# A change to a kernel

A Trainium2 kernel in Tile for eight cores. Each change is traced through the code before it is run; then its result is given, and at the end why.

## The inputs

From the reference program:

~~~python
kernel_name = 'mk_hybrid_d1_jaxref_r8_f1d7cb'
~~~

The reference program's inputs, by name, type and shape, before any split over the cores:

~~~text
L0_attn_a_hidden_states: bfloat16 [1, 2048, 256]
L0_attn_a_Wq: bfloat16 [256, 384]
L0_attn_a_Wk: bfloat16 [256, 384]
L0_attn_a_Wv: bfloat16 [256, 384]
L0_attn_a_Wa: bfloat16 [256, 6]
L0_attn_a_Wb: bfloat16 [256, 6]
L0_attn_a_Wg: bfloat16 [256, 384]
L0_attn_a_Wo: bfloat16 [384, 256]
L0_attn_a_conv_q: bfloat16 [384, 4]
L0_attn_a_conv_k: bfloat16 [384, 4]
L0_attn_a_conv_v: bfloat16 [384, 4]
L0_attn_a_rms_w: bfloat16 [64]
L0_attn_b_Wq: bfloat16 [256, 256]
L0_attn_b_Wkv: bfloat16 [256, 64]
L0_attn_b_Wk: bfloat16 [64, 256]
L0_attn_b_Wv: bfloat16 [64, 256]
L0_attn_b_Wo: bfloat16 [256, 256]
L0_ffn_gate_up_proj: bfloat16 [8, 352, 256]
L0_ffn_down_proj: bfloat16 [8, 256, 176]
L0_ffn_router_w: bfloat16 [8, 256]
~~~

## The kernel

This version passes the check below.

~~~python
import math
import ml_dtypes
import numpy as np
import concourse.bass as bass
from concourse import mybir
BF = mybir.dt.bfloat16
F32 = mybir.dt.float32
ALU = mybir.AluOpType
ACTF = mybir.ActivationFunctionType
ALL = ("core_a", "core_b", "hbm")
NC8 = [list(range(8))]
A, B, FF = "L0_attn_a_", "L0_attn_b_", "L0_ffn_"
NWARM = 19
MAGIC = 1.5 * 2.0**23
EPS = 1e-5
def input_shard_spec():
    return {
        A + "hidden_states": (None, ALL, None),
        FF + "gate_up_proj": (ALL, None, None),
        FF + "down_proj": (None, ALL, None),
    }
def _tables():
    bf = ml_dtypes.bfloat16
    p = np.arange(128)
    cb = np.zeros((128, 128 + 128 + 128 + 272 + 512), np.float32)
    cb[:, 0:128] = np.eye(128)
    cb[:, 128:256] = (p[:, None] // 32 == p[None, :] // 32)
    cb[:, 256:384] = (p[:, None] // 16 == p[None, :] // 16)
    vb = np.zeros((128, 2, 8, 17))
    vb[p[:, None], :, (p // 16)[:, None], :] = 1.0
    cb[:, 384:656] = vb.reshape(128, 272)
    k = p[:, None]
    q = p[None, :]
    Bm = (q >= k).astype(np.float32)
    Am = (k > q).astype(np.float32)
    cb[:, 656:1168] = np.concatenate([Bm, Bm, Am, Am], 1)
    cf = np.zeros((128, 20), np.float32)
    invf = 1.0 / 10000.0 ** (np.arange(0, 64, 2) / 64.0)
    ip = invf[p % 32] / (2 * math.pi)
    cf[:, 0] = -ip
    cf[:, 1] = ip
    cf[:, 2] = 0.5
    cf[:, 3] = 0.5
    cf[:, 4] = -0.5
    cf[:, 5] = math.pi / 2
    cf[:, 6] = (p // 16) % 2 == 0
    cf[:, 7] = (p // 16) % 2 == 1
    cf[:, 8:16] = -2e-6 * np.arange(8)
    cf[:, 16] = EPS
    cf[:, 17] = MAGIC
    pc = np.zeros((8, 128, 1 + 32 + 32), np.float32)
    for r in range(8):
        pc[r, :, 0] = float(r > 0)
        na = np.array([1.0 if c >= r else 0.0 for c in range(8)])
        pc[r, :, 1:33] = np.tile(na, 4)
        pc[r, :, 33:65] = np.tile(1 - na, 4)
    pm = np.zeros((8, 128, 256), np.float32)
    for r in range(8):
        if r > 0:
            pm[r] = 1.0
        else:
            pm[r, :, 128:256] = (k % 16) <= q
    return cb.astype(bf), cf, pc.reshape(8 * 128, 65), pm.astype(bf).reshape(8 * 128, 256)
def kernel(tc, ins, outs, stage=4):
    nc = tc.nc
    out = outs[0]
    cbn, cfn, pcn, pmn = _tables()
    cb_d, cf_d = nc.inline_tensor(cbn, name="tab_bf"), nc.inline_tensor(cfn, name="tab_f")
    pc_d, pm_d = nc.inline_tensor(pcn, name="tab_core"), nc.inline_tensor(pmn, name="tab_mask")
    hs = ins[A + "hidden_states"]
    V, S, G, T = nc.vector, nc.scalar, nc.gpsimd, nc.tensor
    TO = (1, 0)
    with tc.sbuf_pool(name="w", bufs=1) as W, tc.psum_pool(name="ps", bufs=1) as PS:
        def sb(name, shape, dt=BF, **kw):
            return W.tile(shape, dt, name=name, **kw)
        def big(name, shape, dt=F32):
            return PS.tile(shape, dt, name=name, tag="big", bufs=2, padded_shape=None)
        rg = [sb("rg%d" % t, [128, 8, 256]) for t in range(2)]
        rc = sb("rc", [96, 8, 6], F32)
        guT = sb("guT", [128, 8, 2, 352])
        dnT = sb("dnT", [128, 8, 11, 32])
        rl1 = sb("rl1", [64, 8, 128])
        rxh = sb("rxh", [4, 8, 256])
        rlp = sb("rlp", [64, 8, 16])
        rfl = sb("rfl", [128, 8, 2], F32)
        cnt = sb("cnt", [128, 2], F32)
        def ld(eng, name, shape, src, dt=BF):
            t = sb(name, shape, dt)
            eng.dma_start(out=t[:], in_=src)
            return t
        wz = sb("wz", [128, 256])
        V.memset(wz[:], 1.0)
        def tset(n, after=None):
            name = {6: "natural_log_exp_and_others", 18: "silu_and_others"}[n]
            if after is None:
                S.preload_act_table_set(name)
            else:
                with tc.issue_after(after.ins):
                    S.preload_act_table_set(name)
        def warm(n, src=None, tag="y"):
            src = wz[:] if src is None else src
            kk = src.shape[0]
            pw = PS.tile([128, 256], F32, name="pw", tag=tag, bufs=2)
            for _ in range(n):
                T.matmul(pw[:], wz[0:kk, 0:128], src, start=True, stop=True)
        x0a = sb("x0a", [128, 2, 256])
        x0 = [x0a[:, t, :] for t in range(2)]
        SY = nc.sync
        wab_n = sb("wabn", [128, 2, 2, 6])
        cv = sb("cv", [96, 2, 4, 4])
        SY.dma_start(out=x0a[:], in_=hs[0].rearrange("(t p) d -> p t d", p=128))
        cf = ld(S, "cf", [128, 20], cf_d[:, :], F32)
        tset(6)
        SY.dma_start(out=wab_n[:, 0], in_=ins[A + "Wa"].rearrange("(k p) n -> p k n", p=128))
        SY.dma_start(out=wab_n[:, 1], in_=ins[A + "Wb"].rearrange("(k p) n -> p k n", p=128))
        cba = ld(SY, "cba", [128, 384], cb_d[:, 0:384])
        SY.dma_start(out=cv[:, :, 1, :], in_=ins[A + "conv_k"].rearrange("(th p e) j -> e p th j", p=96, e=2)[0])
        SY.dma_start(out=cv[:, :, 0, :], in_=ins[A + "conv_q"].rearrange("(th p e) j -> e p th j", p=96, e=2)[0])
        wk = ld(SY, "wk", [128, 2, 384], ins[A + "Wk"].rearrange("(k p) n -> p k n", p=128))
        wq = ld(SY, "wq", [128, 2, 384], ins[A + "Wq"].rearrange("(k p) n -> p k n", p=128))
        SY.dma_start(out=cv[:, :, 2:4, :], in_=ins[A + "conv_v"].rearrange("(th p e) j -> p th e j", p=96, e=2))
        wv = ld(SY, "wv", [128, 2, 384], ins[A + "Wv"].rearrange("(k p) n -> p k n", p=128))
        spid = nc.sync.partition_id()
        pc = ld(SY, "pc", [128, 65], pc_d[bass.ds(spid * 128, 128), :], F32)
        gun = ld(SY, "gun", [88, 4, 256], ins[FF + "gate_up_proj"][0].rearrange("(a p) d -> p a d", p=88))
        wg = ld(SY, "wg", [128, 2, 384], ins[A + "Wg"].rearrange("(k p) n -> p k n", p=128))
        dwn = ld(SY, "dwn", [32, 8, 176], ins[FF + "down_proj"].rearrange("e d h -> d e h"))
        rwn = ld(SY, "rwn", [8, 256], ins[FF + "router_w"][:, :])
        wo = ld(SY, "wo", [96, 2, 2, 256], ins[A + "Wo"].rearrange("(th p e) n -> p th e n", p=96, e=2))
        rw = sb("rw", [96, 2])
        for hh in range(3):
            SY.dma_start(out=rw[hh * 32:(hh + 1) * 32, :], in_=ins[A + "rms_w"].rearrange("(p e) -> p e", e=2))
        bwq = ld(SY, "bwq", [128, 2, 256], ins[B + "Wq"].rearrange("(k p) n -> p k n", p=128))
        bwkv = ld(SY, "bwkv", [128, 2, 64], ins[B + "Wkv"].rearrange("(k p) n -> p k n", p=128))
        cbb_ = ld(SY, "cbb_", [128, 784], cb_d[:, 384:1168])
        bwk = ld(SY, "bwk", [64, 256], ins[B + "Wk"][:, :])
        bwv = ld(SY, "bwv", [64, 256], ins[B + "Wv"][:, :])
        pm = ld(SY, "pm", [128, 256], pm_d[bass.ds(spid * 128, 128), :])
        bwo = ld(SY, "bwo", [128, 2, 256], ins[B + "Wo"].rearrange("(k p) n -> p k n", p=128))
        ident = cba[:, 0:128]
        ones96 = cba[0:96, 128:224]
        bd16 = cba[:, 256:384].rearrange("p (h n) -> p h n", h=8)
        bdv = cbb_[:, 0:272].rearrange("p (d h n) -> p d h n", d=2, h=8)
        amask = cbb_[:, 272:784]
        neghalf, halfpi, epsc, magic = cf[:, 4:5], cf[:, 5:6], cf[:, 16:17], cf[:, 17:18]
        flag = pc[:, 0:1]
        with tc.collective(replica_groups=NC8, shared_outs=[rg[0][:], rg[1][:], rc[:], guT[:], dnT[:], rl1[:], rlp[:], rxh[:], rfl[:]], sems=9) as cc:
            def gather(i, dst, src, dflat, sflat):
                inc = cc.remote_dma_broadcast_einops(dflat, sflat, remote_sem=cc.sems[i], repeat="R p f -> S p R f")
                cc.wait_inc(cc.sems[i], inc, acquire=[dst])
            lastact = [None]
            def rstd_act(mv, rs, n=128):
                S.activation(out=rs, in_=mv, func=ACTF.Ln, bias=epsc[0:n, :])
                lastact[0] = S.activation(out=rs, in_=rs, func=ACTF.Exp, scale=-0.5)
                return lastact[0]
            def rstd_pool(mv, rs):
                G.tensor_scalar(out=rs, in0=mv, scalar1=EPS, scalar2=None, op0=ALU.add)
                G.tensor_tensor(out=rs, in0=rs, in1=neghalf, op=ALU.pow)
            def ln_tile(x, tag, how, evac):
                st, mv, rs = sb("st" + tag, [128, 6], F32), sb("mv" + tag, [128, 2], F32), sb("rs" + tag, [128, 1], F32)
                V.bn_stats(out=st[:], in_=x)
                V.bn_aggr(out=mv[:], in_=st[:])
                (rstd_act if how == "act" else rstd_pool)(mv[:, 1:2], rs[:])
                hn = sb("hn" + tag, [128, 256])
                V.tensor_scalar(out=hn[:], in0=x, scalar1=mv[:, 0:1], scalar2=rs[:], op0=ALU.subtract, op1=ALU.mult)
                pt = PS.tile([128, 2, 128], BF, name="pt" + tag, tag="m", bufs=2)
                for k in range(2):
                    T.transpose(pt[:, k, :], hn[:, k * 128:(k + 1) * 128], ident)
                xt = sb("xt" + tag, [128, 2, 128])
                if evac == "act":
                    S.copy(out=xt[:], in_=pt[:])
                else:
                    V.tensor_copy(xt[:], pt[:])
                return xt
            ET = mybir.EngineType
            x1 = [None, None]
            with tc.manual_schedule(engines={ET.PE, ET.DVE, ET.Activation, ET.Pool}):
                ppid = nc.gpsimd.partition_id()
                bc2 = lambda a: a[:].unsqueeze(1).broadcast_to([96, 2, 256])
                sc = sb("sc", [96, 2, 4, 4], F32)
                D = [sb("D%d" % i, [96, 2, 2, 4, 96]) for i in range(2)]
                def dscale(eng, lo):
                    eng.tensor_tensor(out=sc[:, :, lo:lo + 2, :], in0=cv[:, :, lo:lo + 2, :], in1=cf[0:96, lo:lo + 2].unsqueeze(1).unsqueeze(3).broadcast_to([96, 2, 2, 4]), op=ALU.mult)
                def diag(eng, i, th, s):
                    eng.tensor_tensor(out=D[i][:, th, s], in0=ident[0:96, 0:96].unsqueeze(1).broadcast_to([96, 4, 96]),
                                      in1=sc[:, th, 2 * i + s, :].unsqueeze(2).broadcast_to([96, 4, 96]), op=ALU.mult)
                warm(NWARM)
                wab = sb("wab", [128, 2, 2, 6, 32])
                G.tensor_copy(wab[:].rearrange("p a k h r -> p (a k h) r"), wab_n[:].rearrange("p a k h -> p (a k h)").unsqueeze(2).broadcast_to([128, 24, 32]))
                mv3, rs3 = sb("mv3", [128, 2, 2], F32), sb("rs3", [128, 2], F32)
                for i in range(2):
                    st = sb("sta%d" % i, [128, 6], F32)
                    V.bn_stats(out=st[:], in_=x0[i])
                    V.bn_aggr(out=mv3[:, i, :], in_=st[:])
                rstd_act(mv3[:, :, 1], rs3[:])
                tset(18)
                hn = [sb("hna%d" % i, [128, 256]) for i in range(2)]
                xto, xth = sb("xto", [128, 2, 256]), sb("xth", [128, 2, 4])
                for i in (1, 0):
                    V.tensor_scalar(out=hn[i][:], in0=x0[i], scalar1=mv3[:, i, 0:1], scalar2=rs3[:, i:i + 1], op0=ALU.subtract, op1=ALU.mult)
                gather(7, rxh[:], hn[1][124:128, :], rxh[:], hn[1][124:128, :])
                pt = [PS.tile([128, 2, 128], BF, name="pta%d" % i, tag="m", bufs=2) for i in range(2)]
                for i in (1, 0):
                    for k in range(2):
                        T.transpose(pt[i][:, k, :], hn[i][:, k * 128:(k + 1) * 128], ident)
                    V.tensor_copy(xto[:, :, i * 128:(i + 1) * 128], pt[i][:])
                tA, alpha, tB = sb("tA", [96, 2, 256], F32), sb("alpha", [96, 2, 256], F32), sb("tB", [96, 2, 256])
                for ab in range(2):
                    pl = PS.tile([96, 2, 256], F32, name="pl%d" % ab, tag="y", bufs=2)
                    for th in range(2):
                        for k in range(2):
                            T.matmul(pl[:, th, :], wab[:, ab, k, 3 * th:3 * th + 3, :].rearrange("p h r -> p (h r)"), xto[:, k, :], start=(k == 0), stop=(k == 1))
                    S.activation(out=(tA if ab == 0 else tB)[:], in_=pl[:], func=ACTF.Tanh, scale=0.5)
                dscale(V, 0)
                diag(V, 0, 0, 1)
                diag(V, 0, 0, 0)
                xhs = sb("xhs", [4, 256])
                G.tensor_copy(xhs[:], rxh[:, bass.ds((ppid + 7) % 8, 1), :].rearrange("p a b -> p (a b)"))
                G.tensor_scalar(out=alpha[:], in0=tA[:], scalar1=0.5, scalar2=0.5, op0=ALU.mult, op1=ALU.add)
                dscale(G, 2)
                for th in range(2):
                    for s in range(2):
                        diag(G, 1, th, s)
                ysb, pps = [None] * 4, [None] * 4
                def proj(s, w, eo):
                    pps[s] = PS.tile([96, 2, 512], F32, name="proj%d" % s, tag="big", bufs=2)
                    for th in range(2):
                        for k in range(2):
                            T.matmul(pps[s][:, th, 4:260], w[:, k, th * 192 + eo:(th + 1) * 192:2], xto[:, k, :], start=(k == 0), stop=(k == 1))
                def projh(s, w, eo, eng):
                    for th in range(2):
                        for k in range(2):
                            T.matmul(pps[s][:, th, 0:4], w[:, k, th * 192 + eo:(th + 1) * 192:2], xth[:, k, :], start=(k == 0), stop=(k == 1), skip_group_check=True)
                    y = sb("y%d" % s, [96, 2, 260])
                    if eng == "act":
                        S.copy(out=y[:], in_=pps[s][:, :, 0:260])
                    else:
                        V.tensor_copy(y[:], pps[s][:, :, 0:260])
                    ysb[s] = y
                proj(1, wk, 0)
                proj(0, wq, 0)
                pth = PS.tile([128, 2, 4], BF, name="pth", tag="m", bufs=2)
                for k in range(2):
                    T.transpose(pth[:, k, :], xhs[:, k * 128:(k + 1) * 128], ident[0:4, 0:4])
                V.tensor_scalar(out=xth[:], in0=pth[:], scalar1=flag, scalar2=None, op0=ALU.mult)
                projh(1, wk, 0, "act")
                projh(0, wq, 0, "dve")
                diag(V, 0, 1, 1)
                diag(V, 0, 1, 0)
                Pc = sb("Pc", [96, 2, 256])
                for th in range(2):
                    V.tensor_tensor_scan(out=Pc[:, th, :], data0=alpha[:, th, :], data1=alpha[:, th, :], initial=pc[0:96, 0:1], op0=ALU.mult, op1=ALU.bypass)
                Sx = sb("Sx", [96, 6], F32)
                wos, rwf = sb("wos", [96, 2, 2, 256]), sb("rwf", [96, 2], F32)
                G.tensor_copy(rwf[:], rw[:])
                for e in range(2):
                    G.tensor_scalar(out=wos[:, :, e, :], in0=wo[:, :, e, :], scalar1=rwf[:, e:e + 1], scalar2=None, op0=ALU.mult)
                G.tensor_copy(Sx[:, 4:6], Pc[:, :, 255])
                proj(2, wv, 0)
                projh(2, wv, 0, "act")
                sn, cs, loc, pu, pv, rr, nf, fa = ([None, None] for _ in range(8))
                vb, p1, p2, wr, sg, pg = ([None, None] for _ in range(6))
                gT, dT, rwT = sb("gT", [128, 2, 352]), sb("dT", [128, 11, 32]), sb("rwT", [128, 2, 8])
                pgt = [None, None]
                def delta_mm(th):
                    pu[th] = PS.tile([96, 256], F32, name="pu%d" % th, tag="y", bufs=2)
                    for n, i in enumerate((1, 0)):
                        for j in range(4):
                            T.matmul(pu[th][:], D[0][:, th, i, j, :], ysb[i][:, th, 1 + j:257 + j], start=(n == 0 and j == 0), stop=(n == 1 and j == 3))
                def v_mm(th):
                    pv[th] = PS.tile([96, 2, 256], F32, name="pv%d" % th, tag="m", bufs=2)
                    for e in range(2):
                        for j in range(4):
                            T.matmul(pv[th][:, e, :], D[1][:, th, e, j, :], ysb[2 + e][:, th, 1 + j:257 + j], start=(j == 0), stop=(j == 3))
                def g_mm(th):
                    pg[th] = PS.tile([96, 2, 256], F32, name="pg%d" % th, tag="y", bufs=2)
                    for e in range(2):
                        for k in range(2):
                            T.matmul(pg[th][:, e, :], wg[:, k, th * 192 + e:(th + 1) * 192:2], xto[:, k, :], start=(k == 0), stop=(k == 1))
                def gun_mm(k):
                    pgt[k] = PS.tile([128, 352], BF, name="pgt%d" % k, tag="m", bufs=2)
                    for a in range(4):
                        T.transpose(pgt[k][:, a * 88:(a + 1) * 88], gun[:, a, k * 128:(k + 1) * 128], ident[0:88, 0:88])
                def f_rr(th):
                    rr[th], nf[th], fa[th] = (sb("%s%d" % (n, th), [96, 256], F32) for n in ("rr", "nf", "fa"))
                    S.activation(out=rr[th][:], in_=pu[th][:], func=ACTF.Identity, bias=magic[0:96, :])
                def f_nf(th):
                    V.scalar_tensor_tensor(out=nf[th][:], in0=rr[th][:], scalar=-MAGIC, in1=pu[th][:], op0=ALU.add, op1=ALU.subtract)
                def f_sin(th):
                    sn[th], cs[th] = sb("sn%d" % th, [96, 256]), sb("cs%d" % th, [96, 256])
                    S.activation(out=fa[th][:], in_=nf[th][:], func=ACTF.Abs)
                    S.activation(out=sn[th][:], in_=nf[th][:], func=ACTF.Sin, scale=-6.283185)
                    S.activation(out=cs[th][:], in_=fa[th][:], func=ACTF.Sin, scale=-6.283185, bias=halfpi[0:96, :])
                def f_vb(th):
                    vb[th], p1[th], p2[th], wr[th] = (sb("%s%d" % (n, th), [96, 2, 256]) for n in ("vb", "p1", "p2", "wr"))
                    V.scalar_tensor_tensor(out=vb[th][:], in0=tB[:, th, :].unsqueeze(1).broadcast_to([96, 2, 256]), scalar=1.0, in1=pv[th][:], op0=ALU.add, op1=ALU.mult)
                def f_rot(th):
                    V.tensor_tensor(out=p2[th][:], in0=vb[th][:], in1=bc2(sn[th]), op=ALU.mult)
                    V.tensor_tensor(out=p1[th][:], in0=vb[th][:], in1=bc2(cs[th]), op=ALU.mult)
                    V.tensor_tensor(out=wr[th][:, 0], in0=p1[th][:, 0], in1=p2[th][:, 1], op=ALU.subtract)
                    V.tensor_tensor(out=wr[th][:, 1], in0=p1[th][:, 1], in1=p2[th][:, 0], op=ALU.add)
                def f_scan(th):
                    loc[th] = sb("loc%d" % th, [96, 2, 256])
                    for e in range(2):
                        V.tensor_tensor_scan(out=loc[th][:, e, :], data0=alpha[:, th, :], data1=wr[th][:, e, :], initial=0.0, op0=ALU.mult, op1=ALU.add)
                    V.tensor_copy(Sx[:, 2 * th:2 * th + 2], loc[th][:, :, 255])
                delta_mm(0)
                f_rr(0)
                f_nf(0)
                proj(3, wv, 1)
                projh(3, wv, 1, "act")
                gun_mm(0)
                S.copy(out=gT[:, 0, :], in_=pgt[0][:])
                f_sin(0)
                gun_mm(1)
                S.copy(out=gT[:, 1, :], in_=pgt[1][:])
                v_mm(0)
                f_vb(0)
                delta_mm(1)
                f_rr(1)
                f_rot(0)
                f_nf(1)
                f_sin(1)
                v_mm(1)
                f_vb(1)
                gather(0, guT[:], gT[:], guT[:].rearrange("p r k n -> p r (k n)"), gT[:].rearrange("p k n -> p (k n)"))
                g_mm(0)
                g_mm(1)
                f_scan(0)
                f_rot(1)
                for th in range(2):
                    sg[th] = sb("sg%d" % th, [96, 2, 256])
                    S.activation(out=sg[th][:], in_=pg[th][:], func=ACTF.Silu)
                tset(6)
                dwp = sb("dwp", [32, 11, 8, 16])
                G.tensor_copy(dwp[:], dwn[:].rearrange("d e (t i) -> d t e i", i=16))
                pdt = PS.tile([128, 11, 32], BF, name="pdt", tag="m", bufs=2)
                for t in range(11):
                    T.transpose(pdt[:, t, :], dwp[:, t].rearrange("d e i -> d (e i)"), ident[0:32, 0:32])
                S.copy(out=dT[:], in_=pdt[:])
                prw = PS.tile([128, 2, 8], BF, name="prw", tag="m", bufs=2)
                for k in range(2):
                    T.transpose(prw[:, k, :], rwn[:, k * 128:(k + 1) * 128], ident[0:8, 0:8])
                S.copy(out=rwT[:], in_=prw[:])
                pa = [PS.tile([96, 2, 256], F32, name="pa%d" % th, tag="big", bufs=2) for th in range(2)]
                for e in range(2):
                    T.matmul(pa[0][:, e, :], ident[0:96, 0:96], loc[0][:, e, :], start=(e == 0), stop=False, skip_group_check=True)
                warm(8, loc[0][:, 0, :])
                f_scan(1)
                guP = sb("guP", [128, 2, 2, 11, 8, 16])
                def permute(eng, k, g, i0):
                    n = min(4, 11 - i0)
                    o, i = guP[:, k, g, i0:i0 + n], guT[:, :, k, g * 176 + i0 * 16:g * 176 + (i0 + n) * 16].rearrange("p e (t i) -> p t e i", i=16)
                    if eng is S:
                        S.copy(out=o, in_=i)
                    else:
                        eng.tensor_copy(o, i)
                permute(G, 0, 0, 4)
                permute(G, 1, 0, 4)
                gather(2, rc[:], Sx[:], rc[:], Sx[:])
                gather(1, dnT[:], dT[:], dnT[:].rearrange("p r t d -> p r (t d)"), dT[:].rearrange("p t d -> p (t d)"))
                for e in range(2):
                    T.matmul(pa[1][:, e, :], ident[0:96, 0:96], loc[1][:, e, :], start=(e == 0), stop=False, skip_group_check=True)
                for k, g in ((0, 1), (1, 1)):
                    permute(G, k, g, 4)
                for k, g in ((0, 0), (1, 0), (0, 1), (1, 1)):
                    permute(G, k, g, 8)
                permute(V, 0, 0, 0)
                permute(S, 1, 0, 0)
                permute(V, 0, 1, 0)
                permute(S, 1, 1, 0)
                warm(6, loc[1][:, 0, :])
                ca, cbb, cy = sb("ca", [96, 2, 2, 8], F32), sb("cbb", [96, 4, 8], F32), sb("cy", [96, 4, 8], F32)
                V.tensor_tensor(out=ca[:], in0=rc[:, :, 4:6].rearrange("p c t -> p t c").unsqueeze(2).broadcast_to([96, 2, 2, 8]), in1=pc[0:96, 1:33].rearrange("p (t e c) -> p t e c", e=2, t=2), op=ALU.max)
                V.tensor_tensor(out=cbb[:], in0=rc[:, :, 0:4].rearrange("p c s -> p s c"), in1=pc[0:96, 33:65].rearrange("p (s c) -> p s c", s=4), op=ALU.mult)
                V.tensor_tensor_scan(out=cy[:].rearrange("p s c -> p (s c)"), data0=ca[:].rearrange("p t e c -> p (t e c)"), data1=cbb[:].rearrange("p s c -> p (s c)"), initial=0.0, op0=ALU.mult, op1=ALU.add)
                dg = sb("dg", [96, 4, 96])
                ag, a1, sq, pss, lnr, rms = ([None, None] for _ in range(6))
                for th in range(2):
                    for e in range(2):
                        s = 2 * th + e
                        if s != 1:
                            V.tensor_scalar(out=dg[:, s, :], in0=ident[0:96, 0:96], scalar1=cy[:, s, 7:8], scalar2=None, op0=ALU.mult)
                        else:
                            S.activation(out=dg[:, s, :], in_=ident[0:96, 0:96], func=ACTF.Copy, scale=cy[:, s, 7:8])
                        T.matmul(pa[th][:, e, :], dg[:, s, :], Pc[:, th, :], start=False, stop=(e == 1), skip_group_check=True)
                    sq[th] = sb("sq%d" % th, [96, 2, 256])
                    S.activation(out=sq[th][:], in_=pa[th][:], func=ACTF.Square)
                    pss[th] = PS.tile([96, 256], F32, name="pss%d" % th, tag="m", bufs=2)
                for th in range(2):
                    for e in range(2):
                        T.matmul(pss[th][:], ones96, sq[th][:, e, :], start=(e == 0), stop=(e == 1))
                    lnr[th], rms[th] = sb("lnr%d" % th, [96, 256], F32), sb("rms%d" % th, [96, 256])
                    S.activation(out=lnr[th][:], in_=pss[th][:], func=ACTF.Ln, scale=1.0 / 64, bias=epsc[0:96, :])
                    S.activation(out=rms[th][:], in_=lnr[th][:], func=ACTF.Exp, scale=-0.5)
                for th in range(2):
                    a1[th], ag[th] = sb("a1%d" % th, [96, 2, 256]), sb("ag%d" % th, [96, 2, 256])
                    V.tensor_tensor(out=a1[th][:], in0=pa[th][:], in1=sg[th][:], op=ALU.mult)
                    if th == 1:
                        V.tensor_tensor(out=ag[0][:], in0=a1[0][:], in1=bc2(rms[0]), op=ALU.mult)
                        V.tensor_tensor(out=ag[1][:], in0=a1[1][:], in1=bc2(rms[1]), op=ALU.mult)
                px = [PS.tile([128, 256], F32, name="px%d" % t, tag="y", bufs=2) for t in range(2)]
                for th in range(2):
                    for t in TO:
                        for e in range(2):
                            T.matmul(px[t][:], ag[th][:, e, t * 128:(t + 1) * 128], wos[:, th, e, :], start=(th == 0 and e == 0), stop=(th == 1 and e == 1))
                for t in TO:
                    x1[t] = sb("x1_%d" % t, [128, 256], F32)
                    V.tensor_tensor(out=x1[t][:], in0=px[t][:], in1=x0[t], op=ALU.add)
                warm(10, ag[1][:, 0, :], "m")
            def ffn(xin, t, tag, xt, odt):
                tag = tag + str(t)
                plg = PS.tile([128, 8], F32, name="plg" + tag, tag="m", bufs=2)
                for k in range(2):
                    T.matmul(plg[:], xt[:, k, :], rwT[:, k, :], start=(k == 0), stop=(k == 1))
                lg, mx, bb, th_, mk = (sb(n + tag, [128, w], F32) for n, w in (("lg", 8), ("mx", 8), ("bb", 1), ("th", 8), ("mk", 8)))
                V.tensor_tensor(out=lg[:], in0=plg[:], in1=cf[:, 8:16], op=ALU.add)
                V.max(out=mx[:], in_=lg[:])
                V.scalar_tensor_tensor(out=bb[:], in0=mx[:, 0:1], scalar=mx[:, 1:2], in1=neghalf, op0=ALU.add, op1=ALU.mult)
                S.activation(out=th_[:], in_=lg[:], func=ACTF.Tanh, bias=bb[:])
                V.tensor_scalar(out=mk[:], in0=lg[:], scalar1=mx[:, 1:2], scalar2=None, op0=ALU.is_ge)
                cw = sb("cw" + tag, [128, 8, 16])
                V.scalar_tensor_tensor(out=cw[:], in0=th_[:].unsqueeze(2).broadcast_to([128, 8, 16]), scalar=1.0, in1=mk[:].unsqueeze(2).broadcast_to([128, 8, 16]), op0=ALU.add, op1=ALU.mult)
                pcw = PS.tile([128, 128], BF, name="pcw" + tag, tag="m", bufs=2)
                T.transpose(pcw[:], cw[:].rearrange("p e i -> p (e i)"), ident)
                cwT = sb("cwT" + tag, [128, 128])
                V.tensor_copy(cwT[:], pcw[:])
                py = PS.tile([128, 256], F32, name="py" + tag, tag="y", bufs=2)
                for i0 in (0, 4, 8):
                    n = min(4, 11 - i0)
                    pgu = PS.tile([128, 2, 4, 128], F32, name="pgu%s%d" % (tag, i0), tag="big", bufs=2)
                    for g in range(2):
                        for i in range(n):
                            for k in range(2):
                                T.matmul(pgu[:, g, i, :], guP[:, k, g, i0 + i].rearrange("p e i -> p (e i)"), xt[:, k, :], start=(k == 0), stop=(k == 1))
                    sl, pr, ac = (sb("%s%s%d" % (nm, tag, i0), [128, 4, 128], tag=nm, bufs=3) for nm in ("sl", "pr", "ac"))
                    lastact[0] = S.activation(out=sl[:, 0:n], in_=pgu[:, 0, 0:n], func=ACTF.Silu)
                    V.tensor_tensor(out=pr[:, 0:n], in0=pgu[:, 1, 0:n], in1=sl[:, 0:n], op=ALU.mult)
                    V.tensor_tensor(out=ac[:, 0:n], in0=pr[:, 0:n], in1=cwT[:].unsqueeze(1).broadcast_to([128, n, 128]), op=ALU.mult)
                    for i in range(n):
                        T.matmul(py[:], ac[:, i, :], dnT[:, :, i0 + i, :], start=(i0 + i == 0), stop=(i0 + i == 10))
                xo = sb("xo" + tag, [128, 256], odt)
                V.scalar_tensor_tensor(out=xo[:], in0=py[:], scalar=0.5, in1=xin[:], op0=ALU.mult, op1=ALU.add)
                return xo
            def finish(xs, bfs):
                for t in TO:
                    if not bfs:
                        xb = sb("xb%d" % t, [128, 256])
                        S.copy(out=xb[:], in_=xs[t][:])
                    else:
                        xb = xs[t]
                    gather(3 + t, rg[t][:], xb[:], rg[t][:], xb[:])
                    ov = out[0].rearrange("(r t p) d -> t p r d", r=8, t=2)[t]
                    nc.sync.dma_start(out=ov[:, 0:4], in_=rg[t][:, 0:4])
                    S.dma_start(out=ov[:, 4:8], in_=rg[t][:, 4:8])
            if stage == 1:
                return finish(x1, False)
            xts = {t: ln_tile(x1[t][:], "f%d" % t, "act", "dve") for t in TO}
            tset(18, lastact[0])
            x2 = [None, None]
            for t in TO:
                x2[t] = ffn(x1[t], t, "a", xts[t], F32)
            tset(6, lastact[0])
            if stage == 2:
                return finish(x2, False)
            va = sb("va", [128, 3, 16, 17])
            G.memset(va[:, 1:3, :, 16:17], 1.0)
            G.tensor_copy(va[:, 0, :, 16:17], flag.unsqueeze(1).broadcast_to([128, 16, 1]))
            vP = sb("vP", [128, 2, 8, 17])
            G.tensor_copy(vP[:], bdv)
            lat, qp, kT = [None] * 2, [None] * 2, [None] * 3
            for t in TO:
                xt = ln_tile(x2[t][:], "b%d" % t, "pool" if t == 1 else "act", "act")
                plat = PS.tile([64, 128], F32, name="plat%d" % t, tag="m", bufs=2)
                for k in range(2):
                    T.matmul(plat[:], bwkv[:, k, :], xt[:, k, :], start=(k == 0), stop=(k == 1))
                lat[t] = sb("lat%d" % t, [64, 128])
                V.tensor_copy(lat[t][:], plat[:])
                if t == 1:
                    gather(5, rl1[:], lat[1][:], rl1[:], lat[1][:])
                else:
                    gather(6, rlp[:], lat[0][:, 0:16], rlp[:], lat[0][:, 0:16])
                pq = PS.tile([128, 2, 128], F32, name="pq%d" % t, tag="m", bufs=2)
                for d in range(2):
                    for k in range(2):
                        T.matmul(pq[:, d, :], bwq[:, k, d * 128:(d + 1) * 128], xt[:, k, :], start=(k == 0), stop=(k == 1))
                qp[t] = sb("qp%d" % t, [128, 2, 2, 128])
                S.activation(out=qp[t][:, :, 0, :], in_=pq[:], func=ACTF.Copy, scale=cf[:, 6:7])
                V.tensor_scalar(out=qp[t][:, :, 1, :], in0=pq[:], scalar1=cf[:, 7:8], scalar2=None, op0=ALU.mult)
                def kv(src, b, fl):
                    pk = PS.tile([128, 2, 128], F32, name="pk%d" % b, tag="m", bufs=2)
                    for d in range(2):
                        T.matmul(pk[:, d, :], bwk[:, d * 128:(d + 1) * 128], src, start=True, stop=True)
                    kT[b] = sb("kT%d" % b, [128, 2, 128])
                    V.tensor_copy(kT[b][:], pk[:])
                    pvv = PS.tile([128, 16, 16], F32, name="pvv%d" % b, tag="m", bufs=2)
                    T.matmul(pvv[:].rearrange("p h n -> p (h n)"), src, bwv[:], start=True, stop=True)
                    if fl is None:
                        V.tensor_copy(va[:, b, :, 0:16], pvv[:])
                    else:
                        V.tensor_scalar(out=va[:, b, :, 0:16], in0=pvv[:], scalar1=fl, scalar2=None, op0=ALU.mult)
                kv(lat[t][:], 1 + t, None)
                if t == 1:
                    latH = sb("latH", [64, 128])
                    G.tensor_copy(latH[:], rl1[:, bass.ds((ppid + 7) % 8, 1), :].rearrange("p a b -> p (a b)"))
                    kv(latH[:], 0, flag)
            latP, kP = sb("latP", [64, 8, 16]), sb("kP", [128, 2, 8, 16])
            G.tensor_copy(latP[:], rlp[:, 0, :].unsqueeze(1).broadcast_to([64, 8, 16]))
            pkp = PS.tile([128, 2, 16], F32, name="pkp", tag="m", bufs=2)
            for d in range(2):
                T.matmul(pkp[:, d, :], bwk[:, d * 128:(d + 1) * 128], latP[:, 0, :], start=True, stop=True)
            V.tensor_tensor(out=kP[:], in0=pkp[:].unsqueeze(2).broadcast_to([128, 2, 8, 16]), in1=bd16.unsqueeze(1).broadcast_to([128, 2, 8, 16]), op=ALU.mult)
            pvp = PS.tile([128, 2, 8, 16], F32, name="pvp", tag="m", bufs=2)
            T.matmul(pvp[:].rearrange("p d h n -> p (d h n)"), latP[:].rearrange("p a b -> p (a b)"), bwv[:], start=True, stop=True)
            V.tensor_tensor(out=vP[:, :, :, 0:16], in0=pvp[:], in1=bdv[:, :, :, 0:16], op=ALU.mult)
            eP = sb("eP", [128, 2, 2, 128])
            def persist_scores():
                psp = PS.tile([128, 2, 2, 128], F32, name="psp", tag="m", bufs=2)
                for t in range(2):
                    for d in range(2):
                        for par in range(2):
                            T.matmul(psp[:, t, d, :], kP[:, d].rearrange("p h n -> p (h n)"), qp[t][:, d, par, :], start=(par == 0), stop=(par == 1))
                S.activation(out=eP[:], in_=psp[:], func=ACTF.Exp, scale=0.25)
                V.tensor_tensor(out=eP[:], in0=eP[:], in1=pm[:].rearrange("p (t q) -> p t q", t=2).unsqueeze(2).broadcast_to([128, 2, 2, 128]), op=ALU.mult)
            x3 = [None, None]
            for t in TO:
                po = PS.tile([128, 16, 17], F32, name="po%d" % t, tag="y", bufs=2)
                first = True
                for d in range(2):
                    for jj in range(2):
                        pS = PS.tile([128, 2, 2, 2, 128], F32, name="pS%d%d%d" % (t, d, jj), tag="big", bufs=2)
                        for bi in range(2):
                            for b2 in range(2):
                                j = 2 * jj + b2
                                rows = slice(j * 32, (j + 1) * 32)
                                T.matmul(pS[:, b2, bi], kT[1 + t - bi][rows, d, :], qp[t][rows, d], start=(bi == 0), stop=(bi == 1), tile_position=(j * 32, 0), skip_group_check=True)
                        eS, mS = (sb("%s%d%d%d" % (n, t, d, jj), [128, 2, 2, 2, 128], tag=n, bufs=3) for n in ("eS", "mS"))
                        lastact[0] = S.activation(out=eS[:], in_=pS[:], func=ACTF.Exp, scale=0.25)
                        V.tensor_tensor(out=mS[:].rearrange("p j b a q -> p j (b a q)"), in0=eS[:].rearrange("p j b a q -> p j (b a q)"), in1=amask.unsqueeze(1).broadcast_to([128, 2, 512]), op=ALU.mult)
                        if t == 1 and d == 0 and jj == 1:
                            persist_scores()
                        for b2 in range(2):
                            for par in range(2):
                                h = d * 8 + 4 * jj + 2 * b2 + par
                                for bi in range(2):
                                    T.matmul(po[:, h, :], mS[:, b2, bi, par, :], va[:, 1 + t - bi, h, :], start=first, stop=False, skip_group_check=True)
                                    first = False
                for d in range(2):
                    T.matmul(po[:, d * 8:(d + 1) * 8, :].rearrange("p h n -> p (h n)"), eP[:, t, d, :], vP[:, d].rearrange("p h n -> p (h n)"), start=False, stop=(d == 1), skip_group_check=True)
                okk = sb("okk%d" % t, [128, 16], F32)
                den = sb("den%d" % t, [128, 16], F32)
                V.tensor_copy(den[:], po[:, :, 16])
                V.tensor_scalar(out=okk[:], in0=den[:], scalar1=1e-30, scalar2=None, op0=ALU.is_gt)
                V.scalar_tensor_tensor(out=okk[:], in0=den[:], scalar=1e30, in1=okk[:], op0=ALU.is_lt, op1=ALU.mult, accum_out=cnt[:, t:t+1])
                rcp, on = sb("rcp%d" % t, [128, 16], F32), sb("on%d" % t, [128, 256])
                V.reciprocal(out=rcp[:], in_=po[:, :, 16])
                V.tensor_tensor(out=on[:].rearrange("p (h n) -> p h n", h=16), in0=po[:, :, 0:16], in1=rcp[:].unsqueeze(2).broadcast_to([128, 16, 16]), op=ALU.mult)
                pt = PS.tile([128, 2, 128], BF, name="oT%d" % t, tag="m", bufs=2)
                for k in range(2):
                    T.transpose(pt[:, k, :], on[:, k * 128:(k + 1) * 128], ident)
                oT = sb("oTs%d" % t, [128, 2, 128])
                V.tensor_copy(oT[:], pt[:])
                px = PS.tile([128, 256], F32, name="pxb%d" % t, tag="m", bufs=2)
                for k in range(2):
                    T.matmul(px[:], oT[:, k, :], bwo[:, k, :], start=(k == 0), stop=(k == 1))
                x3[t] = sb("x3_%d" % t, [128, 256], F32)
                V.tensor_tensor(out=x3[t][:], in0=px[:], in1=x2[t][:], op=ALU.add)
            if stage == 3:
                return finish(x3, False)
            gather(8, rfl[:], cnt[:], rfl[:].rearrange("p r t -> p (r t)") if False else rfl[:], cnt[:])
            rs_ = sb("rs_", [128, 1], F32)
            V.reduce_sum(out=rs_[:], in_=rfl[:].rearrange("p r t -> p (r t)"), axis=mybir.AxisListType.X)
            onesf = sb("onesf", [128, 1], F32)
            V.memset(onesf[:], 1.0)
            pf = PS.tile([1, 1], F32, name="pf", tag="m", bufs=2)
            T.matmul(pf[:], rs_[:], onesf[:], start=True, stop=True)
            fli = sb("fli", [1, 1], mybir.dt.int32)
            V.tensor_copy(fli[:], pf[:])
            reg = nc.values_load(fli[0:1, 0:1], min_val=0, max_val=32768)
            xts = {t: ln_tile(x3[t][:], "g%d" % t, "pool", "dve") for t in TO}
            tset(18, lastact[0])
            x4 = [None, None]
            for t in TO:
                x4[t] = ffn(x3[t], t, "c", xts[t], BF)
            finish(x4, True)
            with tc.If(reg < 32768):
                for t in TO:
                    V.tensor_scalar(out=x4[t][:], in0=x4[t][:], scalar1=1.0, scalar2=None, op0=ALU.mult)
                    gather(3 + t, rg[t][:], x4[t][:], rg[t][:], x4[t][:])
                    ov = out[0].rearrange("(r t p) d -> t p r d", r=8, t=2)[t]
                    nc.sync.dma_start(out=ov[:, 0:4], in_=rg[t][:, 0:4])
                    S.dma_start(out=ov[:, 4:8], in_=rg[t][:, 4:8])
~~~

## The check

Each version is built for the chip and then run in the instruction-level simulator with its race detector on. The run must end, and the outputs must be finite and agree with the reference within bounds. A version can fail by a data race, a semaphore race, a deadlock, NaN or inf, wrong values, a read of memory that it has not written, or a refusal by the build. The simulator fills memory that was never written with NaN and refuses most reads of bytes that still belong to an earlier tile. Tile gives a tile its slot at its first write; tiles of one tag take their slots in the order in which the code first writes them, while other ready work may be reordered; a deadlock over slots is found when the kernel is built. The race detector takes semaphore waits and drains, with what follows from them, as order. Queue order serves between TensorE's matmuls and transposes, except in the row-tile case below; on another engine it does not order a compute instruction's write after an earlier compute instruction's read, whatever the distance. It also counts as data races, when nothing orders them, two engines on one PSUM bank and 32-partition quadrant, reads included; two matmuls from different row tiles of one tiling mode into one bank and quadrant; and two Pool instructions in which different Q7 cores both read or both write the same 16 partitions, the cores being counted from each operand's start partition. A wait on an engine's compute instruction covers its earlier compute instructions. Most reads of SBUF or PSUM bytes last written under another tensor's name are refused, padding included.

## Change 1, to the kernel above

~~~diff
--- before.py
+++ after.py
@@ -583,7 +583,7 @@
             for t in TO:
                 x4[t] = ffn(x3[t], t, "c", xts[t], BF)
             finish(x4, True)
-            with tc.If(reg < 32768):
+            with tc.If(reg < 42768):
                 for t in TO:
                     V.tensor_scalar(out=x4[t][:], in0=x4[t][:], scalar1=1.0, scalar2=None, op0=ALU.mult)
                     gather(3 + t, rg[t][:], x4[t][:], rg[t][:], x4[t][:])
~~~

### Trace

**1. The diff.** One hunk: `with tc.If(reg < 32768):` becomes `with tc.If(reg < 42768):`. It alters only the branch condition. The body it guards touches `x4[0]`, `x4[1]`, `rg[0]`, `rg[1]`, `cc.sems[3]`, `cc.sems[4]` and `out`. No tile, tag, PSUM bank or shape is added.

**2. The value of reg.** `cnt[:, t:t+1]` gets `accum_out` of `(den < 1e30) * okk`, with `okk = den > 1e-30`. Each term is 1 for a finite positive denominator, and there are 16 heads, so a row yields 16. Two columns and 128 partitions give 4096 per core. `gather(8, rfl[:], cnt[:], ...)` brings all eight cores, so `reduce_sum` gives 256 per partition and the ones matmul gives 256 * 128 = 32768, exact in fp32. Denominators are sums of exponentials with the diagonal key kept by `Bm = (q >= k)`, so every test should hold.

**3. The branch before and after.** Before, 32768 < 32768 is false and the body is dead at run time. After, `max_val=32768` bounds reg below 42768, so the body runs on all eight cores, whatever the denominators are. The branch is the same on every core, so no core waits for peers that skipped it. A deadlock from divergent branches is closed by the gathered sum.

**4. Values in the body.** `V.tensor_scalar(out=x4[t][:], ..., scalar1=1.0, ..., op0=ALU.mult)` multiplies bf16 by 1.0 in place, so the bytes keep their values. The second gather sends the same rows and the second output DMAs write the same rows of `ov`. Wrong values and NaN would not follow from the arithmetic. The question left is order.

**5. First trip, t=1, receiver side.** `finish(x4, True)` does `gather(4, rg[1][:], ...)`, then `nc.sync.dma_start(out=ov[:, 0:4], in_=rg[1][:, 0:4])` and `S.dma_start(out=ov[:, 4:8], in_=rg[1][:, 4:8])`. The body does `gather(3 + t, ...)` again with t=1: the same `rg[1]` and the same `cc.sems[4]`. Take cores 0 and 5. Core 0's second broadcast writes slot 0 of core 5's `rg[1]`. Core 5's SY DMA is a reader of that slot. Does anything order core 5's read before core 0's write?

Core 0 may know its own waits and its own output DMAs. No printed line sends a message from core 5 to core 0 after core 5's output DMA. Core 5's first-round contribution to `sems[4]` was issued before that DMA, and so was the one to `sems[3]` with respect to the DMA's completion. Semaphore waits on core 0 therefore carry nothing about core 5's read. The Trainium skill's DMA page says that completion semaphores are the ordering an author has, and here none crosses back. The write and the read are unordered: a data race on `rg[1]`, slot 0, of core 5.

**6. Could a ready handshake close it?** `tc.collective(..., shared_outs=[rg[0][:], ...], sems=9)` lists the buffers once and provides nine semaphores, one for each gather index 0 to 8. Whether the library adds a fresh ready signal for a second use of `rg[1]` lies in code not printed. `gather` itself shows only a send and a `cc.wait_inc`. On the printed lines nothing closes it.

**7. Semaphore reuse.** Core 5 waits on `sems[4]` for the eight first-round increments. Core 0's second-round increment goes to the same semaphore. If core 3's first copy to core 5 is late, core 0's second increment could help to meet core 5's first wait. That is a semaphore race as well. Each broadcast's data lands before its increment, so the memory conflict of step 5 is met ahead of it within that transfer.

**8. Second trip, t=0.** `gather(3, ...)` into `rg[0]` repeats the pattern with `sems[3]`. Its first-round readers are the latest DMAs in `finish`, so the window is no narrower. The in-place write of `x4[t]` also follows the first broadcast's read of `x4[t]`. Tile tracks that locally, provided the send's local completion is recorded, which is unseen.

**9. Build rules.** The compare constant grows from 32768 to 42768. The old constant already exceeded a signed 16-bit field, so no new width is crossed there. The body was already built in the passing version, so space and slots are unaltered.

**10. Forecast.** The change makes a dormant second exchange live. Remote writes into `rg` with no order after the peers' output DMAs rank first, since they exist on every schedule. The reused semaphores 3 and 4 rank second. An unseen per-use handshake is the main way to pass. The forecast is a data race on `rg`.

Verdict before the run: it fails with a data race (chance of passing: 17 in 100).

### Result

The version failed with a data race.

~~~text
concourse.bass_interp.WorkerRaceCondition: Worker process crashed during simulation: 1 (exit code 1), 2 (exit code 1), 3 (exit code 1), 4 (exit code 1), 5 (exit code 1), 6 (exit code 1), 7 (exit code 1), 8 (exit code 1)
Worker 1 raised bass_rust.RaceCondition: Multi-core race on rg1_101: prior op issued by core 0, current op issued by core 2 (detected on core 0)
WRITE(rg1_101) without proper synchronization with prior op READ(rg1_101) that updates DMAHW4_88 to 64, but this WRITE only waited on DMAHW4_88 >= 48. The prior op is SDMA packets on HWDGE queue of SP (qSPDynamicHW) engines 0,1,2,3,4,5,6,7,8,9,10,11,12,13,14,15 (#26 on engine 0).
Prior Instruction I-1316 :  SP DMACopy wait:S[DMAHW4_88]>=48 out=[dt.bfloat16@out_set+32768:[[256, 128], [65536, 4], [1, 256]]] in=[dt.bfloat16@rg1_101_set:[[2048, 128], [256, 4], [1, 256]]] queue=qSPDynamicHW mode=Copy oob_is_err=True cce_op=AluOpType.bypass single_packet=False ant_dge_precooked=True  update:S[DMAHW4_88]+=16 layer=timed_kernel
Current Instruction I-1324 :  PL RemoteDMABroadcastHostgenTriggerAnt wait:S[monotonic_255]>=R[Pool_monotonic_255_cnt] out=[dt.bfloat16@rg1_101_set:[[2048, 128], [1, 2048]]] in=[dt.bfloat16@xoc1_1214_set:[[256, 128], [1, 256]]] contiguous_bytes=512 remote_sem=105 remote_sem_name=collective_4_88 local_sem_update=SyncUpdate(sync_type='semaphore', id=124, ant_name='DMAHOSTGEN2_88', update_mode='sem-add-imm', update_value=16, update_reg=None) src_stride_d=0 src_stride_i=262144 src_stride_j=0 dst_stride_s=512 dst_stride_i=262144 dst_stride_j=0 dim_i=128 dim_j=1 dst_shared=False cce=0 cce_dtype=0 rep [cut]
Prior Instruction Traceback:
File "kernel.py", line 585, in kernel
finish(x4, True)
File "kernel.py", line 454, in finish
nc.sync.dma_start(out=ov[:, 0:4], in_=rg[t][:, 0:4])
~~~

## Trying a fix

Step 5 found it: core 2's repeated broadcast, I-1324, writes rg1_101 on core 0 unordered with core 0's SP output read, I-1316, which takes DMAHW4_88 from 48 to 64. Fresh buffers cure t=1 and t=0; fresh semaphores cure step 7's reuse.

~~~diff
--- before.py
+++ after.py
@@ -77,4 +77,5 @@
             return PS.tile(shape, dt, name=name, tag="big", bufs=2, padded_shape=None)
         rg = [sb("rg%d" % t, [128, 8, 256]) for t in range(2)]
+        rh = [sb("rh%d" % t, [128, 8, 256]) for t in range(2)]
         rc = sb("rc", [96, 8, 6], F32)
         guT = sb("guT", [128, 8, 2, 352])
@@ -145,5 +146,5 @@
         neghalf, halfpi, epsc, magic = cf[:, 4:5], cf[:, 5:6], cf[:, 16:17], cf[:, 17:18]
         flag = pc[:, 0:1]
-        with tc.collective(replica_groups=NC8, shared_outs=[rg[0][:], rg[1][:], rc[:], guT[:], dnT[:], rl1[:], rlp[:], rxh[:], rfl[:]], sems=9) as cc:
+        with tc.collective(replica_groups=NC8, shared_outs=[rg[0][:], rg[1][:], rc[:], guT[:], dnT[:], rl1[:], rlp[:], rxh[:], rfl[:], rh[0][:], rh[1][:]], sems=11) as cc:
             def gather(i, dst, src, dflat, sflat):
                 inc = cc.remote_dma_broadcast_einops(dflat, sflat, remote_sem=cc.sems[i], repeat="R p f -> S p R f")
@@ -587,6 +588,6 @@
                 for t in TO:
                     V.tensor_scalar(out=x4[t][:], in0=x4[t][:], scalar1=1.0, scalar2=None, op0=ALU.mult)
-                    gather(3 + t, rg[t][:], x4[t][:], rg[t][:], x4[t][:])
+                    gather(9 + t, rh[t][:], x4[t][:], rh[t][:], x4[t][:])
                     ov = out[0].rearrange("(r t p) d -> t p r d", r=8, t=2)[t]
-                    nc.sync.dma_start(out=ov[:, 0:4], in_=rg[t][:, 0:4])
-                    S.dma_start(out=ov[:, 4:8], in_=rg[t][:, 4:8])
+                    nc.sync.dma_start(out=ov[:, 0:4], in_=rh[t][:, 0:4])
+                    S.dma_start(out=ov[:, 4:8], in_=rh[t][:, 4:8])
~~~

Each remote buffer and semaphore now serves one round, so no peer read precedes a second remote write. The two new tiles take 8 KiB per partition, which a rough total leaves room for. Remaining risks are the limit on collective semaphores and a hidden race on x4 or on the rows of out written twice; local tracking likely orders both. A pass is more likely. Chance of passing: 80 in 100.

The patched version passed the check.

The run confirms that the second round passes with its own buffers and semaphores; it was not run on a chip. It does not separate the new `rh` tiles from semaphores 9 and 10. The patch cures the fault and keeps the body live, at the price of 8 KiB per partition and two more semaphores. Both trips of the loop are mended, and no other buffer is gathered into twice.

## Why change 1 failed

The rule: a push needs an order after the receiver's earlier reads of the bytes that it overwrites. `cc.wait_inc` executes nothing by default; it makes this core's later accesses to the `acquire` buffers wait, and it tells no peer that a read is done.

In the passing kernel `reg < 32768`, false at the likely 32768, kept the second round from running.

The second round carries the same bytes to the same rows, so on a chip (not run) the reported overlap would leave the data unchanged; of this read and write only the checker would complain.

The trace in hindsight. The outcome and cause were right, and step 5 decided it.

False in step 5: "No printed line sends a message from core 5 to core 0 after core 5's output DMA". In the code, the t=0 gather in `finish` (on `sems[3]`) follows the t=1 output DMAs, and the body's own `gather(3 + t, ...)` sends to all cores as well; but nothing makes core 0's second `rg[1]` push wait for a send that follows the end of core 5's read. Unsupported in the same step: that the `sems[3]` contribution is issued before the DMA's completion; no printed line orders the two either way.

Loose in step 7: "waits on `sems[4]` for the eight first-round increments". Eight senders add 2 each, 16 in all, and it is the output DMAs, as later readers of `rg[1]`, that wait for the count.

Step 6 left an unseen handshake open; the result settles that none ordered this pair. The semaphore reuse of step 7 is not in the message shown; the patched version lacks it, so the run does not test it separately.

To carry over. When a change makes a second broadcast into an already gathered buffer live, look for something that tells every sender that each receiver's reads have finished; a wait on the receiving core alone does not, and the semaphore's reuse needs the same check.
